# A change to a kernel

A Trainium2 kernel in Tile for eight cores. Each change is traced through the code before it is run; then its result is given, and at the end why.

## The inputs

From the reference program:

~~~python
kernel_name = 'mk_macaron_d1_jaxref_r8_f296b4'
~~~

The reference program's inputs, by name, type and shape, before any split over the cores:

~~~text
L0_attn_x: bfloat16 [4, 512, 128]
L0_attn_wq: bfloat16 [128, 16, 64]
L0_attn_bq: bfloat16 [16, 64]
L0_attn_wk: bfloat16 [128, 16, 64]
L0_attn_bk: bfloat16 [16, 64]
L0_attn_wv: bfloat16 [128, 16, 64]
L0_attn_bv: bfloat16 [16, 64]
L0_attn_wo: bfloat16 [16, 64, 128]
L0_attn_bo: bfloat16 [128]
L0_ffn_gate_w: bfloat16 [128, 8]
L0_ffn_gate_b: bfloat16 [8]
L0_ffn_w1: bfloat16 [8, 128, 512]
L0_ffn_b1: bfloat16 [8, 512]
L0_ffn_w2: bfloat16 [8, 512, 128]
L0_ffn_b2: bfloat16 [8, 128]
L0_ffn_ln_g: bfloat16 [128]
L0_ffn_ln_b: bfloat16 [128]
~~~

## The kernel

This version passes the check below.

~~~python
import concourse.bass as bass
from concourse import mybir
from concourse.libnrt import get_dma_mask_from_physical, logical_to_physical_core_id
AF = mybir.ActivationFunctionType
OP = mybir.AluOpType
BF = mybir.dt.bfloat16
F32 = mybir.dt.float32
ET = mybir.EngineType
EPS_LN = 1e-5
EPS_Z = 1e-6
TEMP = 0.9
NE = 8
def input_shard_spec():
    return {"L0_attn_x": ("core_a", ("core_b", "hbm"), None), "L0_attn_wo": (("core_b", "hbm"), None, None)}
def _route(arm, rank):
    lg = arm.logical
    node = arm.node_id_4
    me = logical_to_physical_core_id(lg, node, trn_type="TRN2")
    dst = logical_to_physical_core_id(lg - lg % 8 + rank, node, trn_type="TRN2")
    mask = get_dma_mask_from_physical(me, dst)
    return dict(pid=dst % 8, routing_id=arm.pa.rid, dma_engine_mask=mask), bin(mask).count("1")
def kernel(tc, ins, outs):
    nc = tc.nc
    V, S, G, T = nc.vector, nc.scalar, nc.gpsimd, nc.tensor
    out = outs[0]
    ins = {k: v[tuple(slice(None) for _ in v.shape)] for k, v in ins.items()}
    nosync = mybir.DependencyInfo(mybir.DependencyClass.NoSync, mybir.DependencyReason.DATA)
    def behind(i, after):
        tc.add_manual_dep(i.ins, after.ins.name, nosync, reason="issue order")
    with (
        tc.sbuf_pool(name="const", bufs=1) as cp,
        tc.sbuf_pool(name="work", bufs=4) as wp,
        tc.sbuf_pool(name="small", bufs=6) as sp,
        tc.psum_pool(name="big", bufs=4) as pbig,
        tc.psum_pool(name="py", bufs=2) as py,
        tc.psum_pool(name="pf", bufs=1) as pf,
        tc.psum_pool(name="pm", bufs=1) as pm,
    ):
        def row_bc(ap, n, p=128):
            return ap.rearrange("(o d) -> o d", o=1).to_broadcast([p, n])
        def ctile(shape, dt, name):
            return cp.tile(shape, dt, name=name)
        x0 = ctile([128, 2, 128], BF, "x0")
        w1s = ctile([128, NE, 512], BF, "w1s")
        w1 = ctile([128, NE, 512], BF, "w1")
        w2 = ctile([128, NE, 4, 128], BF, "w2")
        gwb = ctile([128, 8], BF, "gwb")
        g0b = ctile([128, 8], BF, "g0b")
        b2sb = ctile([8, 128], BF, "b2sb")
        lng_b = ctile([128, 128], BF, "lng_b")
        lnb_b = ctile([128, 128], BF, "lnb_b")
        bo_b = ctile([128, 128], BF, "bo_b")
        bq_r = ctile([64, 128], BF, "bq_r")
        mone = ctile([128, 1], F32, "mone")
        bkv = ctile([128, 512], BF, "bkv")
        wk = ctile([128, 1024], BF, "wk")
        wv = ctile([128, 1024], BF, "wv")
        wq = ctile([128, 1024], BF, "wq")
        wo = ctile([128, 2, 128], BF, "wo")
        wtile = ctile([128, 512], BF, "wtile")
        idf = ctile([128, 128], F32, "idf")
        idb = ctile([128, 128], BF, "idb")
        mt = ctile([128, 128], BF, "mt")
        mhalf = ctile([128, 1], F32, "mhalf")
        xn = ctile([128, 4, 128], F32, "xn")
        ones = ctile([128, 128], BF, "ones")
        dum = ctile([128, 1], F32, "dum")
        gw = ctile([128, 8], F32, "gw")
        gp = ctile([128, 128], F32, "gp")
        lnb_h = ctile([128, 128], F32, "lnb_h")
        ind = ctile([64, 4, 128], BF, "ind")
        selz = ctile([16, 8, 2, 64], BF, "selz")
        ksb = ctile([128, 2, 8, 16], BF, "ksb")
        kvp = ctile([128, 2, 4, 136], BF, "kvp")
        kvr = ctile([128, 2, 4, 136], BF, "kvr")
        kv2 = ctile([128, 2, 2, 128], F32, "kv2")
        kvs = ctile([128, 2, 128], BF, "kvs")
        w2s = ctile([128, 2, 2, 128], BF, "w2s")
        gath = ctile([128, 2, 8, 128], BF, "gath")
        x1 = ctile([128, 2, 128], F32, "x1")
        x2 = ctile([128, 2, 128], F32, "x2")
        x1b = ctile([128, 2, 128], F32, "x1b")
        xo = ctile([128, 2, 128], BF, "xo")
        xaT = ctile([128, 2, 128], BF, "xaT")
        km = ctile([128, 2, 1024], BF, "km")
        vv = ctile([128, 2, 1024], BF, "vv")
        qm = ctile([128, 2, 8, 128], BF, "qm")
        qz = ctile([128, 2, 8, 128], BF, "qz")
        W2 = ctile([128, 2, 8, 128], BF, "W2")
        G.memset(bkv[:], 1.0)
        G.memset(bq_r[:], 1.0)
        P = nc.sync
        def ld_w1(e):
            P.dma_start(out=w1s[:, e:e + 2], in_=ins["L0_ffn_w1"][e:e + 2].rearrange("e d f -> d e f"))
        def ld_w2(e):
            P.dma_start(out=w2[:, e:e + 2], in_=ins["L0_ffn_w2"][e:e + 2].rearrange("e (p j) d -> p e j d", j=4))
        P.dma_start(out=x0[:], in_=ins["L0_attn_x"].rearrange("b p d -> p b d"))
        ld_w1(0)
        P.dma_start(out=w1[127:128], in_=ins["L0_ffn_b1"].rearrange("(o e) f -> o e f", o=1))
        ld_w1(2)
        ld_w2(0)
        ld_w1(4)
        ld_w2(2)
        ld_w1(6)
        ld_w2(4)
        P.dma_start(out=b2sb[:], in_=ins["L0_ffn_b2"])
        ld_w2(6)
        P.dma_start(out=lng_b[:], in_=row_bc(ins["L0_ffn_ln_g"], 128))
        P.dma_start(out=lnb_b[:], in_=row_bc(ins["L0_ffn_ln_b"], 128))
        P.dma_start(out=wk[:], in_=ins["L0_attn_wk"].rearrange("f h d -> f (h d)"))
        P.dma_start(out=bkv[0:33:32], in_=ins["L0_attn_bk"].rearrange("(a h) d -> a (h d)", a=2))
        P.dma_start(out=bkv[64:97:32], in_=ins["L0_attn_bv"].rearrange("(a h) d -> a (h d)", a=2))
        P.dma_start(out=wv[:], in_=ins["L0_attn_wv"].rearrange("f h d -> f (h d)"))
        P.dma_start(out=bo_b[:], in_=row_bc(ins["L0_attn_bo"], 128))
        P.dma_start(out=wq[:], in_=ins["L0_attn_wq"].rearrange("f h d -> f (h d)"))
        bq_f = ins["L0_attn_bq"].rearrange("(c t) d -> c (t d)", t=2)
        P.dma_start(out=bq_r[0:4, :], in_=bq_f[0:4])
        P.dma_start(out=bq_r[32:36, :], in_=bq_f[4:8])
        P.dma_start(out=wo[:], in_=ins["L0_attn_wo"].rearrange("(c t) m f -> (t m) c f", t=2))
        class Blk:
            pass
        last_pow = [None]
        def rstd(mv):
            ve = sp.tile([128, 1], F32, name="ve")
            V.tensor_scalar(ve[:], mv[:, 1:2], EPS_LN, None, op0=OP.add)
            r = sp.tile([128, 1], F32, name="rstd")
            last_pow[0] = G.tensor_tensor(r[:], ve[:], mhalf[:], op=OP.pow)
            return r
        def stats(xap):
            st = sp.tile([128, 6], F32, name="st")
            V.bn_stats(st[:], xap)
            mv = sp.tile([128, 2], F32, name="mv")
            V.bn_aggr(mv[:], st[:])
            return mv, rstd(mv)
        def prep(e, act):
            ps = pbig.tile([128, 512], F32, name="big")
            T.matmul(ps[:], mt[:], w1s[:, e, :], start=True, stop=True)
            if act:
                S.copy(w1[0:127, e], ps[0:127])
            else:
                V.tensor_copy(w1[0:127, e], ps[0:127])
        def normed(k, i, xb, mv, r):
            V.tensor_scalar(xn[:, i, 0:127], xb[:, 0:127], mv[:, 0:1], r[:], op0=OP.subtract, op1=OP.mult)
            k.tp = pm.tile([128, 128], F32, name="m")
            T.transpose(k.tp[:], xn[:, i], idf[:])
            k.xT = wp.tile([128, 128], BF, name="xT")
            V.tensor_copy(k.xT[:], k.tp[:])
            k.xTf = wp.tile([128, 128], F32, name="xTf")
            S.copy(k.xTf[:], k.tp[:])
        def gates(k):
            lg = pm.tile([128, 8], F32, name="m")
            T.matmul(lg[:], k.xTf[:], gw[:], start=True, stop=True)
            yield
            u = sp.tile([128, 8], F32, name="u")
            V.tensor_copy(u[:], lg[:])
            yield
            mx = sp.tile([128, 8], F32, name="mx")
            V.max(mx[:], u[:])
            yield
            a = sp.tile([128, 8], F32, name="a")
            V.scalar_tensor_tensor(a[:], u[:], mx[:, 0:1], u[:], op0=OP.subtract, op1=OP.add)
            yield
            w = sp.tile([128, 8], F32, name="w")
            V.tensor_scalar(w[:], a[:], mx[:, 1:2], None, op0=OP.subtract)
            th = sp.tile([128, 8], F32, name="th")
            S.activation(th[:], w[:], AF.Tanh, scale=0.5 / TEMP)
            yield
            kh = sp.tile([128, 8], F32, name="kh")
            V.tensor_scalar(kh[:], u[:], mx[:, 1:2], 0.5, op0=OP.is_ge, op1=OP.mult)
            yield
            k.p = sp.tile([128, 8], F32, name="p")
            V.scalar_tensor_tensor(k.p[:], th[:], 1.0, kh[:], op0=OP.add, op1=OP.mult)
            k.acc = wp.tile([128, 128], F32, name="acc")
            yield
        def up(k, e):
            k.h = getattr(k, "h", {})
            hps = pbig.tile([128, 4, 128], F32, name="big")
            for j in range(4):
                T.matmul(hps[:, j], w1[:, e, :].rearrange("d (p j) -> d j p", j=4)[:, j, :], k.xT[:], start=True, stop=True, skip_group_check=True)
            k.h[e] = wp.tile([128, 4, 128], BF, name="hT")
            return S.activation(k.h[e][:], hps[:], AF.Gelu)
        def down(k, e, first):
            y = py.tile([128, 128], F32, name="y")
            for j in range(4):
                T.matmul(y[:], k.h[e][:, j], w2[:, e, j], start=(j == 0), stop=(j == 3))
            if first:
                V.tensor_scalar(k.acc[:], y[:], k.p[:, e:e + 1], None, op0=OP.mult)
            else:
                V.scalar_tensor_tensor(k.acc[:], y[:], k.p[:, e:e + 1], k.acc[:], op0=OP.mult, op1=OP.add)
        def pT(k):
            ptp = pm.tile([8, 128], F32, name="m")
            T.transpose(ptp[:], k.p[:], idf[:])
            k.pT = sp.tile([8, 128], BF, name="pT")
            V.tensor_copy(k.pT[:], ptp[:])
        def bias2(k):
            yb = py.tile([128, 128], F32, name="y")
            T.matmul(yb[:], k.pT[:], b2sb[:], start=True, stop=True)
            V.tensor_tensor(k.acc[:], yb[:], k.acc[:], op=OP.add)
        def finish(k, xres, dst):
            xb2 = wp.tile([128, 128], F32, name="xb2")
            G.tensor_tensor(xb2[:], xres, lnb_h[:], op=OP.add)
            mv, r = stats(k.acc[:])
            t = wp.tile([128, 128], F32, name="t")
            V.scalar_tensor_tensor(t[:], k.acc[:], mv[:, 0:1], gp[:], op0=OP.subtract, op1=OP.mult)
            yield
            V.scalar_tensor_tensor(dst, t[:], r[:], xb2[:], op0=OP.mult, op1=OP.add)
        def ln2(b):
            mv, r = stats(x1[:, b])
            G.tensor_tensor(x1b[:, b], x1[:, b], bo_b[:], op=OP.add)
            yield
            xnb = wp.tile([128, 128], BF, name="xnb")
            V.tensor_scalar(xnb[:], x1[:, b], mv[:, 0:1], r[:], op0=OP.subtract, op1=OP.mult)
            yield
            tp = pm.tile([128, 128], BF, name="m")
            T.transpose(tp[:], xnb[:], idb[:])
            V.tensor_copy(xaT[:, b], tp[:])
            yield
        def chain1(k, b):
            yield from finish(k, x0[:, b], x1[:, b])
            yield from ln2(b)
        def exps(ps):
            e = wp.tile([128, 512], BF, name="e")
            S.activation(e[:], ps, AF.Exp, bias=mone[:])
            return e
        def phi(dst, ps, e):
            V.scalar_tensor_tensor(dst, e[:], 1.0, ps, op0=OP.min, op1=OP.max)
        def kvmm(b, gs):
            pss = []
            for g in gs:
                ps = pbig.tile([128, 512], F32, name="big")
                pss.append(ps)
                n = 2 if g < 2 else 1
                T.matmul(ps[:], ones[32 * g:32 * g + n, :], bkv[32 * g:32 * g + n, :], start=True, stop=False, tile_position=(32 * g, 0), skip_group_check=True)
            for i, g in enumerate(gs):
                h = slice((g % 2) * 512, (g % 2) * 512 + 512)
                T.matmul(pss[i][:], xaT[:, b], (wk, wv)[g // 2][:, h], start=False, stop=True, skip_group_check=True)
            return pss
        def qmm(b):
            pss = []
            for h in range(2):
                ps = pbig.tile([128, 4, 128], F32, name="big")
                pss.append(ps)
                T.matmul(ps[:], bq_r[32 * h:32 * h + 5, :], ind[32 * h:32 * h + 5], start=True, stop=False, tile_position=(32 * h, 0), skip_group_check=True)
            for h in range(2):
                for c in range(4 * h, 4 * h + 4):
                    T.matmul(pss[h][:, c % 4], wq[:, c * 128:(c + 1) * 128], xaT[:, b], start=False, stop=True, skip_group_check=True)
            return [ps[:].rearrange("p c t -> p (c t)") for ps in pss]
        def qdst(b, h):
            return qm[:, b, 4 * h:4 * h + 4].rearrange("p c t -> p (c t)")
        def half(h):
            return slice(512 * h, 512 * h + 512)
        def kvacc(b):
            kvps = [py.tile([128, 4, 128], F32, name="y") for h in range(2)]
            for c in range(8):
                s = slice(c * 128, (c + 1) * 128)
                T.matmul(kvps[c // 4][:, c % 4], vv[:, b, s], km[:, b, s], start=True, stop=True, skip_group_check=True)
            ksp = pm.tile([128, 8], F32, name="m")
            for c in range(8):
                T.matmul(ksp[:, c:c + 1], km[:, b, c * 128:(c + 1) * 128], ones[:, 0:1], start=True, stop=True, skip_group_check=True)
            for h in range(2):
                V.tensor_copy(kvp[0:64, b, 2 * h:2 * h + 2, 0:128].rearrange("p q (c d) -> p q c d", c=2), kvps[h][0:64, :, 0:64].rearrange("p (q c) d -> p q c d", q=2))
                S.copy(kvp[64:128, b, 2 * h:2 * h + 2, 0:128].rearrange("p q (c d) -> p q c d", c=2), kvps[h][64:128, :, 64:128].rearrange("p (q c) d -> p q c d", q=2))
            V.tensor_copy(kvp[:, b, :, 128:136], ksp[:].unsqueeze(1).to_broadcast([128, 4, 8]))
        def kvsend(cc, b):
            for arm in tc.SwitchCoreId([ET.Pool], n=256):
                rank = arm.logical % 8
                tot = 0
                for d in (1, 2, 3, 0):
                    q = (rank + d) % 4
                    rt, n = _route(arm, rank // 4 * 4 + q)
                    tot += n
                    cc.remote_dma(kvr[:, b, rank % 4], kvp[:, b, q], remote_sem=cc.sems[b], **rt)
                cc.wait_inc(cc.sems[b], tot, acquire=[kvr[:, b]])
        def ksums(b):
            for t in range(2):
                r = slice(64 * t, 64 * t + 64)
                with nc.allow_low_precision("bf16 matmul operand"):
                    V.tensor_reduce(ksb[r, b].rearrange("p c h -> p (c h)")[:, t:127 + t:18], kvr[r, b, :, 128:136].rearrange("p s c -> p c s"), axis=mybir.AxisListType.X, op=OP.add)
        def kvsum(b):
            V.tensor_tensor(kv2[:, b], kvr[:, b, 0:2, 0:128], kvr[:, b, 2:4, 0:128], op=OP.add)
            V.tensor_tensor(kvs[:, b], kv2[:, b, 0], kv2[:, b, 1], op=OP.add)
        def w2mm(b):
            w2p = pm.tile([128, 2, 128], F32, name="m")
            for c in range(2):
                for t in range(2):
                    r = slice(64 * t, 64 * t + 64)
                    T.matmul(w2p[r, c], kvs[r, b, 64 * c:64 * c + 64], wo[r, c], start=True, stop=True, tile_position=(64 * t, 64 * t), skip_group_check=True)
            S.copy(w2s[:, b], w2p[:])
        def w2send(cc, b):
            for arm in tc.SwitchCoreId([ET.Pool], n=256):
                rank = arm.logical % 8
                tot = 0
                for d in (1, 2, 3, 0):
                    rt, n = _route(arm, rank // 4 * 4 + (rank + d) % 4)
                    tot += n
                    cc.remote_dma(W2[:, b, 2 * (rank % 4):2 * (rank % 4) + 2], w2s[:, b], remote_sem=cc.sems[4 + b], **rt)
                cc.wait_inc(cc.sems[4 + b], tot, acquire=[W2[:, b]])
        def zfac(b):
            den = pm.tile([128, 16], F32, name="m")
            for c in range(8):
                T.matmul(den[:], qm[:, b, c], ksb[:, b, c], start=(c == 0), stop=(c == 7))
            yield
            de = sp.tile([128, 16], F32, name="de")
            V.tensor_scalar(de[:], den[:], EPS_Z, None, op0=OP.add)
            z = sp.tile([128, 16], F32, name="z")
            V.reciprocal(z[:], de[:])
            zp = pm.tile([16, 128], F32, name="m")
            T.transpose(zp[:], z[:], idf[:])
            yield
            zT = sp.tile([16, 128], BF, name="zT")
            V.tensor_copy(zT[:], zp[:])
            zrs = []
            for h in range(2):
                zr = pbig.tile([128, 4, 128], F32, name="big")
                for c in range(4 * h, 4 * h + 4):
                    T.matmul(zr[:, c % 4], selz[:, c].rearrange("p t d -> p (t d)"), zT[:], start=True, stop=True, skip_group_check=True)
                zrs.append(zr)
            yield
            for h in range(2):
                V.tensor_tensor(qz[:, b, 4 * h:4 * h + 4], qm[:, b, 4 * h:4 * h + 4], zrs[h][:], op=OP.mult)
                yield
        def attn_out(b):
            at = py.tile([128, 128], F32, name="y")
            for c in range(8):
                T.matmul(at[:], qz[:, b, c], W2[:, b, c], start=(c == 0), stop=(c == 7))
            V.tensor_tensor(x2[:, b], at[:], x1b[:, b], op=OP.add)
        def run(g):
            for _ in g:
                pass
        def fill(n):
            ps = pf.tile([128, 512], F32, name="f")
            for _ in range(n):
                T.matmul(ps[:], wtile[:, 0:128], wtile[:], start=True, stop=True, skip_group_check=True)
        def step(g, n=1):
            for _ in range(n):
                next(g, None)
        with tc.manual_schedule(engines={ET.DVE, ET.Activation, ET.PE}):
            V.memset(idf[:], 0.0)
            i0 = G.affine_select(out=idf[:], in_=idf[:], pattern=[[-1, 128]], compare_op=OP.not_equal, fill=1.0, base=0, channel_multiplier=1)
            V.memset(wtile[:], 0.0)
            V.memset(dum[:], 0.0)
            S.activation(dum[:], dum[:], AF.Gelu)
            V.memset(mhalf[:], -0.5)
            V.memset(xn[:, :, 127:128], 1.0)
            V.memset(ones[:], 1.0)
            V.memset(g0b[:], 0.0)
            V.memset(mone[:], -1.0)
            V.tensor_copy(idb[:], idf[:])
            i1 = G.affine_select(out=mt[:], in_=idb[:], pattern=[[0, 128]], compare_op=OP.not_equal, fill=-1.0, base=-127, channel_multiplier=1)
            behind(G.dma_start(out=gwb[0:127], in_=ins["L0_ffn_gate_w"][0:127, :]), i0)
            behind(G.dma_start(out=g0b[0:127], in_=ins["L0_ffn_gate_w"][127:128, :].to_broadcast([127, 8])), i0)
            behind(G.dma_start(out=gwb[127:128], in_=ins["L0_ffn_gate_b"].rearrange("(o e) -> o e", o=1)), i0)
            V.memset(gath[:], 0.0)
            with tc.collective(replica_groups=[list(range(8))], shared_outs=[kvr[:], W2[:], gath[:]], sems=6) as cc:
                fill(9)
                kA, kB = Blk(), Blk()
                mA, rA = stats(x0[:, 0])
                mB, rB = stats(x0[:, 1])
                behind(G.memset(selz[:], 1.0), last_pow[0])
                G.affine_select(out=selz[:], in_=selz[:], pattern=[[-2, 8], [-1, 2], [0, 64]], compare_op=OP.is_equal, fill=0.0, base=0, channel_multiplier=1)
                behind(G.memset(ksb[:], 0.0), last_pow[0])
                behind(G.memset(ind[:], 1.0), last_pow[0])
                for g in (0, 32):
                    G.affine_select(out=ind[g:g + 4], in_=ind[g:g + 4], pattern=[[-1, 4], [0, 128]], compare_op=OP.is_equal, fill=0.0, base=0, channel_multiplier=1)
                prep(0, True)
                prep(1, True)
                normed(kA, 0, x0[:, 0], mA, rA)
                normed(kB, 1, x0[:, 1], mB, rB)
                V.tensor_tensor(gw[:], gwb[:], g0b[:], op=OP.subtract)
                gA, gB = gates(kA), gates(kB)
                chA, chB = chain1(kA, 0), chain1(kB, 1)
                seq = [(kA, 0), (kA, 1), (kB, 0), (kA, 2), (kB, 1), (kA, 3), (kB, 2)] + [(kA, e) for e in range(4, 8)] + [(kB, e) for e in range(3, 8)]
                preps = {0: (2, False), 1: (3, True), 3: (4, False), 5: (5, True), 6: (6, False), 7: (7, False)}
                def ffn(seq, hooks):
                    done = set()
                    LA = 2
                    for i in range(len(seq) + LA):
                        if i < len(seq):
                            up(*seq[i])
                        for f in hooks.get(i, ()):
                            f()
                        if i >= LA:
                            k, e = seq[i - LA]
                            down(k, e, id(k) not in done)
                            done.add(id(k))
                def consts():
                    V.tensor_scalar(gp[:], lng_b[:], 0.5, None, op0=OP.mult)
                    V.tensor_scalar(lnb_h[:], lnb_b[:], 0.5, None, op0=OP.mult)
                hooks = {}
                def hook(i, *fs):
                    hooks.setdefault(i, []).extend(fs)
                hook(0, lambda: prep(2, False), lambda: step(gA), lambda: step(gB))
                hook(1, lambda: prep(3, True), lambda: [step(g) for _ in range(6) for g in (gA, gB)])
                hook(2, lambda: prep(4, False))
                hook(4, lambda: prep(5, True))
                hook(5, lambda: prep(6, False))
                hook(6, lambda: prep(7, False))
                hook(9, lambda: pT(kA), lambda: pT(kB))
                hook(8, lambda: consts())
                hook(10, lambda: bias2(kA))
                hook(13, lambda: step(chA), lambda: bias2(kB))
                hook(14, lambda: step(chA))
                hook(15, lambda: step(chA))
                ffn(seq, hooks)
                step(chA)
                ka = kvmm(0, (0, 1))
                va = kvmm(0, (2, 3))
                eka = [exps(ka[h][:]) for h in range(2)]
                for h in range(2):
                    S.copy(vv[:, 0, half(h)], va[h][:])
                step(chB)
                phi(km[:, 0, half(0)], ka[0][:], eka[0])
                step(chB)
                phi(km[:, 0, half(1)], ka[1][:], eka[1])
                fill(3)
                kvacc(0)
                kvsend(cc, 0)
                step(chB)
                qa = qmm(0)
                eqa = [exps(qa[h]) for h in range(2)]
                step(chB)
                kb = kvmm(1, (0, 1))
                ekb = [exps(kb[h][:]) for h in range(2)]
                phi(qdst(0, 0), qa[0], eqa[0])
                phi(qdst(0, 1), qa[1], eqa[1])
                vb = kvmm(1, (2, 3))
                for h in range(2):
                    S.copy(vv[:, 1, half(h)], vb[h][:])
                phi(km[:, 1, half(0)], kb[0][:], ekb[0])
                ksums(0)
                kvsum(0)
                phi(km[:, 1, half(1)], kb[1][:], ekb[1])
                fill(2)
                w2mm(0)
                w2send(cc, 0)
                kvacc(1)
                kvsend(cc, 1)
                zA = zfac(0)
                step(zA, 2)
                qb = qmm(1)
                eqb = [exps(qb[h]) for h in range(2)]
                step(zA, 3)
                fill(2)
                attn_out(0)
                kA, kB = Blk(), Blk()
                mA, rA = stats(x2[:, 0])
                phi(qdst(1, 0), qb[0], eqb[0])
                phi(qdst(1, 1), qb[1], eqb[1])
                ksums(1)
                kvsum(1)
                w2mm(1)
                w2send(cc, 1)
                fill(4)
                normed(kA, 2, x2[:, 0], mA, rA)
                gA = gates(kA)
                zB = zfac(1)
                fA, fB = finish(kA, x2[:, 0], xo[:, 0]), finish(kB, x2[:, 1], xo[:, 1])
                def store(b):
                    for arm in tc.SwitchCoreId([ET.Pool], n=256):
                        rank = arm.logical % 8
                        rt, n = _route(arm, 0)
                        cc.remote_dma(gath[:, b, rank], xo[:, b], remote_sem=cc.sems[2 + b], **rt)
                        if b == 1 and rank == 0:
                            tot = 0
                            me = logical_to_physical_core_id(arm.logical, arm.node_id_4, trn_type="TRN2")
                            for s in range(8):
                                src = logical_to_physical_core_id(arm.logical + s, arm.node_id_4, trn_type="TRN2")
                                tot += bin(get_dma_mask_from_physical(src, me)).count("1")
                            for i in range(2):
                                cc.wait_inc(cc.sems[2 + i], tot, acquire=[gath[:, i]])
                hooks = {}
                def frontB():
                    kB.mv, kB.r = stats(x2[:, 1])
                hook(1, lambda: run(gA), lambda: step(zB))
                hook(2, lambda: step(zB))
                hook(3, lambda: step(zB, 3), lambda: pT(kA))
                hook(4, lambda: attn_out(1), lambda: bias2(kA))
                hook(5, lambda: frontB())
                hook(7, lambda: normed(kB, 3, x2[:, 1], kB.mv, kB.r))
                hook(8, lambda: run(gB2()))
                hook(11, lambda: step(fA))
                hook(13, lambda: step(fA), lambda: store(0), lambda: pT(kB))
                hook(14, lambda: bias2(kB))
                def gB2():
                    return gates(kB)
                seq = [(kA, e) for e in range(8)] + [(kB, e) for e in range(8)]
                ffn(seq, hooks)
                run(fB)
                store(1)
        o = out.rearrange("b (q p) d -> b p q d", q=4)
        for b in range(2):
            for a in range(2):
                (nc.sync, nc.scalar)[a].dma_start(out=o[2 * a + b], in_=gath[:, b, 4 * a:4 * a + 4])
~~~

## The check

Each version is built for the chip and then run in the instruction-level simulator with its race detector on. The run must end, and the outputs must be finite and agree with the reference within bounds. A version can fail by a data race, a semaphore race, a deadlock, NaN or inf, wrong values, a read of memory that it has not written, or a refusal by the build. The simulator fills memory that was never written with NaN and refuses most reads of bytes that still belong to an earlier tile. Tile gives a tile its slot at its first write; tiles of one tag take their slots in the order in which the code first writes them, while other ready work may be reordered; a deadlock over slots is found when the kernel is built.

## Change 1, to the kernel above

~~~diff
--- before.py
+++ after.py
@@ -87,8 +87,7 @@
         qm = ctile([128, 2, 8, 128], BF, "qm")
         qz = ctile([128, 2, 8, 128], BF, "qz")
         W2 = ctile([128, 2, 8, 128], BF, "W2")
-        G.memset(bkv[:], 1.0)
-        G.memset(bq_r[:], 1.0)
+        late = [G.memset(bkv[:], 1.0), G.memset(bq_r[:], 1.0)]
         P = nc.sync
         def ld_w1(e):
             P.dma_start(out=w1s[:, e:e + 2], in_=ins["L0_ffn_w1"][e:e + 2].rearrange("e d f -> d e f"))
@@ -356,6 +355,8 @@
                 kA, kB = Blk(), Blk()
                 mA, rA = stats(x0[:, 0])
                 mB, rB = stats(x0[:, 1])
+                for m in late:
+                    behind(m, last_pow[0])
                 behind(G.memset(selz[:], 1.0), last_pow[0])
                 G.affine_select(out=selz[:], in_=selz[:], pattern=[[-2, 8], [-1, 2], [0, 64]], compare_op=OP.is_equal, fill=0.0, base=0, channel_multiplier=1)
                 behind(G.memset(ksb[:], 0.0), last_pow[0])
@@ -369,8 +370,7 @@
                 V.tensor_tensor(gw[:], gwb[:], g0b[:], op=OP.subtract)
                 gA, gB = gates(kA), gates(kB)
                 chA, chB = chain1(kA, 0), chain1(kB, 1)
-                seq = [(kA, 0), (kA, 1), (kB, 0), (kA, 2), (kB, 1), (kA, 3), (kB, 2)] + [(kA, e) for e in range(4, 8)] + [(kB, e) for e in range(3, 8)]
-                preps = {0: (2, False), 1: (3, True), 3: (4, False), 5: (5, True), 6: (6, False), 7: (7, False)}
+                seq = [(kA, 0), (kA, 1), (kB, 0), (kA, 2), (kB, 1)] + [(kA, e) for e in range(3, 8)] + [(kB, e) for e in range(2, 8)]
                 def ffn(seq, hooks):
                     done = set()
                     LA = 2
@@ -392,17 +392,18 @@
                 hook(0, lambda: prep(2, False), lambda: step(gA), lambda: step(gB))
                 hook(1, lambda: prep(3, True), lambda: [step(g) for _ in range(6) for g in (gA, gB)])
                 hook(2, lambda: prep(4, False))
-                hook(4, lambda: prep(5, True))
-                hook(5, lambda: prep(6, False))
+                hook(3, lambda: prep(5, True))
+                hook(4, lambda: prep(6, False))
                 hook(6, lambda: prep(7, False))
-                hook(9, lambda: pT(kA), lambda: pT(kB))
-                hook(8, lambda: consts())
+                hook(7, lambda: consts())
+                hook(8, lambda: pT(kA), lambda: pT(kB))
                 hook(10, lambda: bias2(kA))
-                hook(13, lambda: step(chA), lambda: bias2(kB))
+                hook(12, lambda: step(chA))
+                hook(13, lambda: bias2(kB))
                 hook(14, lambda: step(chA))
-                hook(15, lambda: step(chA))
+                hook(16, lambda: step(chA))
+                hook(17, lambda: step(chA))
                 ffn(seq, hooks)
-                step(chA)
                 ka = kvmm(0, (0, 1))
                 va = kvmm(0, (2, 3))
                 eka = [exps(ka[h][:]) for h in range(2)]
@@ -412,46 +413,48 @@
                 phi(km[:, 0, half(0)], ka[0][:], eka[0])
                 step(chB)
                 phi(km[:, 0, half(1)], ka[1][:], eka[1])
-                fill(3)
+                fill(6)
                 kvacc(0)
                 kvsend(cc, 0)
                 step(chB)
+                fill(1)
                 qa = qmm(0)
                 eqa = [exps(qa[h]) for h in range(2)]
                 step(chB)
                 kb = kvmm(1, (0, 1))
                 ekb = [exps(kb[h][:]) for h in range(2)]
+                fill(2)
                 phi(qdst(0, 0), qa[0], eqa[0])
                 phi(qdst(0, 1), qa[1], eqa[1])
                 vb = kvmm(1, (2, 3))
+                ksums(0)
+                kvsum(0)
+                zA = zfac(0)
+                step(zA)
+                w2mm(0)
+                w2send(cc, 0)
                 for h in range(2):
                     S.copy(vv[:, 1, half(h)], vb[h][:])
+                fill(2)
+                step(zA)
                 phi(km[:, 1, half(0)], kb[0][:], ekb[0])
-                ksums(0)
-                kvsum(0)
+                fill(1)
+                step(zA)
                 phi(km[:, 1, half(1)], kb[1][:], ekb[1])
+                step(zA, 2)
                 fill(2)
-                w2mm(0)
-                w2send(cc, 0)
                 kvacc(1)
                 kvsend(cc, 1)
-                zA = zfac(0)
-                step(zA, 2)
-                qb = qmm(1)
-                eqb = [exps(qb[h]) for h in range(2)]
-                step(zA, 3)
                 fill(2)
                 attn_out(0)
                 kA, kB = Blk(), Blk()
                 mA, rA = stats(x2[:, 0])
+                qb = qmm(1)
+                eqb = [exps(qb[h]) for h in range(2)]
                 phi(qdst(1, 0), qb[0], eqb[0])
+                fill(5)
+                normed(kA, 2, x2[:, 0], mA, rA)
                 phi(qdst(1, 1), qb[1], eqb[1])
-                ksums(1)
-                kvsum(1)
-                w2mm(1)
-                w2send(cc, 1)
-                fill(4)
-                normed(kA, 2, x2[:, 0], mA, rA)
                 gA = gates(kA)
                 zB = zfac(1)
                 fA, fB = finish(kA, x2[:, 0], xo[:, 0]), finish(kB, x2[:, 1], xo[:, 1])
@@ -471,10 +474,11 @@
                 hooks = {}
                 def frontB():
                     kB.mv, kB.r = stats(x2[:, 1])
-                hook(1, lambda: run(gA), lambda: step(zB))
-                hook(2, lambda: step(zB))
-                hook(3, lambda: step(zB, 3), lambda: pT(kA))
-                hook(4, lambda: attn_out(1), lambda: bias2(kA))
+                hook(1, lambda: run(gA), lambda: ksums(1), lambda: kvsum(1))
+                hook(2, lambda: w2mm(1), lambda: w2send(cc, 1), lambda: step(zB))
+                hook(3, lambda: step(zB, 2), lambda: pT(kA))
+                hook(4, lambda: step(zB, 2), lambda: bias2(kA))
+                hook(5, lambda: attn_out(1))
                 hook(5, lambda: frontB())
                 hook(7, lambda: normed(kB, 3, x2[:, 1], kB.mv, kB.r))
                 hook(8, lambda: run(gB2()))
~~~

### Trace

1. Diff, hunk by hunk.
 - The `bkv` and `bq_r` memsets are kept in `late`.
 - After both `stats(x0…)`, `late` gets NoSync edges to `last_pow[0]`.
 - The first `seq` is reordered; the unused `preps` goes.
 - Hooks of the first `ffn` move (prep, `consts`, `pT`, `chA`), and the trailing `step(chA)` goes.
 - The attention middle is reordered: `ksums/kvsum(0)`, `zfac(0)`, `w2mm/w2send(0)` come earlier, `qmm(1)` later, with more `fill`. Tags: `big` (4), `y` (2), `m` (1), `f` (1), `e` (4).
 - `ksums/kvsum/w2mm/w2send(1)` move into hooks 1 and 2 of the second `ffn`; `zB` and `attn_out(1)` move to later hooks there, 2 to 5.

2. Late memsets: can the edge form a cycle? The chain is memset `bkv` → sync DMAs into `bkv` → `kvmm`. The pow needs `ve`, from `bn_stats` on `x0`, and `mhalf`. `x0` is the first DMA on `P`, ahead of the `bkv` loads. DVE work before `ve` reads `idf`, and its `G.affine_select` needs no `bkv`. Loads behind `bkv` (`wv`, `bo_b`, `wq`, `bq_r`, `wo`) feed only attention or `x1b`. The memset-to-DMA overlap is a normal tracked dependency and stays. The edge points to an instruction written later; `add_manual_dep` takes a name and the edge is drawn at compile time, so nothing printed refuses it. Acyclic.

3. First `ffn` order: A0 A1 B0 A2 B1 A3 A4 A5 A6 A7 B2…B7, 16 entries, i from 0 to 17. Is each `w1[:, e]` prepared in time? prep 2 at hook 0, used at i=3; prep 3 at 1, used at 5; 4 at 2, used at 6; 5 at 3, used at 7; 6 at 4, used at 8; 7 at 6, used at 9. Hooks run after that trip's `up`, and every use is in a later trip. Every pair occurs once.

4. Gates and accumulators. Seven yields: one step at hook 0, six at hook 1, so `p` and `acc` exist before the first down at i=2. B0 sits at index 2, so its `first` down is at i=4; `bias2(kB)` at 13 adds to an initialised `acc`. `bias2(kA)` at 10 follows `pT` at 8.

5. Does `step(chA)` at 12 read a complete `acc`? A7 is at index 9 and its down is in trip 11. Hook 12 is later, and `bias2(kA)` was at 10. `lnb_h` and `gp` come from `consts` at 7. The chain has four pieces: stats and `t`; `x1` plus `ln2` stats; `xnb`; transpose and `xaT`. Steps at 12, 14, 16, 17 give four, and trip 17 exists since `range(18)`. So `xaT[:, 0]` is written before `kvmm(0, …)`. `chB` still has four steps, the first after B7's down in trip 17. Nothing is lost with the removed call.

6. Middle, tag `big`, four slots. `ka`, `va` take four; `vv` copies and `phi km` free them. `qa` two, `kb` two. `vb` needs `qa` freed by `phi(qdst(0, …))`, which precede `ksums(0)` on DVE. `zr` in the third `zA` step needs two: the `vb` copies on ACT free them, ahead of anything on ACT that needs `zr`. `qmm(1)` follows both `qz` products, written by `step(zA, 2)`. No wait points backwards.

7. Tag `m`, one slot: `step(zA)` writes `den`, then `w2mm(0)` writes `w2p` before the code reads `den`. Does that lock? `w2p` waits for `den`'s reader, the `de` instruction on DVE. DVE order there is `ksums(0)`, `kvsum(0)`, `de`; `de` needs only `den`, already ahead on PE. Then `w2mm`, the ACT copy of `w2p`, and `zp` after the fills. `zp` waits for that copy; ACT has only earlier work before it, last the `eqa` and `ekb` exps. The PE order den, w2mm, fill, zp resolves one at a time.

8. `zA` counts: five pieces (den; zp; zr; qz half 0; qz half 1), steps 1+1+1+2 = 5. `den` reads `qm[:, 0]` after both phi calls and `ksb[:, 0]` after `ksums(0)`. `attn_out(0)` reads a full `qz` and `W2[:, 0]`, acquired by the wait in `w2send(cc, 0)`.

9. `kvacc(1)` needs `vv[:, 1]` and both `km[:, 1]` halves: copies and phis all precede it. Its two `y` tiles are evacuated before `at` needs one. Tag `e`: `eka`, `eqa`, then `ekb` reuses slots that `phi km(0)` frees earlier on DVE; `eqb` comes after the `qa` phis.

10. Could a DVE wait on received data stop the sender on a peer? `ksums(0)` waits for `kvr[:, 0]`; each peer's `kvp[:, 0]` is made by `kvacc(0)`, earlier in its own DVE, ACT and PE order. `w2send(0)` and `kvsend(1)` keep their Pool order. The semaphores 0, 1, 4, 5 each still have one send round and one wait.

11. Second `ffn`. Hook 1: `run(gA)`, then `ksums(1)`, `kvsum(1)` read `kvr[:, 1]`, sent before. Hook 2: `w2mm(1)`, `w2send`, `den`. `m` goes lg, w2p, den, zp, pTp; each has its reader ahead of any blocked instruction. Hook 3 takes two `zB` steps (zp; zr), hook 4 two (qz), 1+2+2 = 5. `zr` holds two `big` slots through `up` at i=4, leaving two that Gelu frees. `attn_out(1)` at 5 follows complete `qz` and `W2[:, 1]`; the list runs it before `frontB`, which reads `x2[:, 1]`.

12. Pool: does `w2send(1)` with its wait block the pow that feeds it? `w2s[:, 1]` lies on PE behind `up(A0)`, hence behind `normed(kA)` and its pow. The pow is written first and ready first; the later `frontB` pow needs `W2[:, 1]` anyway. `store(0)` at 13 follows the second `fA` step.

13. PSUM: banks 4+2+1+1 = 8, unchanged. Extra fills write only `pf`, with no reader. The PSUM page of the Trainium skill says matmul writes land in issue order, so `start=True` fills cannot disturb other banks. `w2mm` uses row tiles 0 and 64 on different quadrants, so the row-tile warning about one bank × quadrant is not met.

14. Weighing: no data race, lost write or wrong count was found. The riskiest access is `w2p` taking `m` while `den` is unread, closed by `V.tensor_scalar(de[:], den[:], …)` being next on DVE. Some doubt remains over the forward manual edge. The forecast is a pass.

Verdict before the run: it passes the check (chance of passing: 82 in 100).

### Result

The version passed the check.

## Why change 1 passed

A near version deadlocked:

~~~text
concourse.bass_interp.DeadlockException: Deadlock detected!
Tile m_6011 (needed by I-6012, InstMatmult from kernel.py::191) is waiting for a slot of tag 'm' (without tag= or offset=, a tile's tag is its name) of pool 'pm' (bufs=1); all of that tag's slots are held by m_6009.
If the tiles on a line above must be live at the same time, raise bufs= for their tag or give some of them another tag.
Core 0, ins I-6014, InstTensorCopy from kernel.py::193 deadlocked waiting for instruction I-6012, InstMatmult from kernel.py::191 to complete in instruction I-6014
[cut]
~~~

From that version to this one:

~~~diff
--- before.py
+++ after.py
@@ -477,6 +477,6 @@
                 hook(1, lambda: run(gA), lambda: ksums(1), lambda: kvsum(1))
                 hook(2, lambda: w2mm(1), lambda: w2send(cc, 1), lambda: step(zB))
-                hook(3, lambda: step(zB, 1), lambda: pT(kA))
-                hook(4, lambda: step(zB, 3), lambda: bias2(kA))
+                hook(3, lambda: step(zB, 2), lambda: pT(kA))
+                hook(4, lambda: step(zB, 2), lambda: bias2(kA))
                 hook(5, lambda: attn_out(1))
                 hook(5, lambda: frontB())
~~~

The place where the near version broke is the single slot of tag `m` in pool `pm` (`bufs=1`) across hooks 2 to 4 of the second `ffn`. `zfac` writes `zp` into `m` just before its second yield. The reader that frees it, `V.tensor_copy(zT[:], zp[:])`, comes only in the third piece. `pT` then takes `m` for `ptp`, and its `V.tensor_copy(k.pT[:], ptp[:])` sits on DVE, whose order is fixed by `manual_schedule`.

Here hook 2 runs piece one. Hook 3 runs `step(zB, 2)`, so the `zT` copy precedes the `pT` copy on DVE, and `ptp` gets the slot.

The near version had `step(zB, 1)` in hook 3. `zp` was still unread when `pT(kA)` was written, and the `zT` copy came in hook 4, behind the `pT` copy. The message fits: `m_6011`, needed by I-6012, is `ptp` (I-6014 is the copy that waits for it); `m_6009`, the holder, is `zp`, the `m` tile that the code writes just before `ptp`.

`w2mm(0)` also takes `m` while `den` is unread, but its reader `S.copy(w2s[:, b], w2p[:])` is on ACT, so DVE reaches `de` unblocked.

The rule comes from the code's written order and the message: in a fixed engine order, the read that frees a slot must not stand behind an instruction that needs the slot's next tile.

On a chip. No chip run of this version is shown, and a pass in the simulator leaves that open.

The trace in hindsight. Step 11 decided it: it set out the order of tag `m` and counted `zB` as 1+2+2 = 5 pieces, with `zp` and `zr` in hook 3. It also said "each has its reader ahead of any blocked instruction", which is true, but did not name the `zT` copy that carries this. Step 14 instead ranked `w2p` over unread `den` as the riskiest access; step 7 had closed that soundly.

No step's conclusion proved false here. Step 13 gave the wrong reason for a true one: the fills leave other banks alone because a `start=True` matmul writes, and clears the written-bits of, only its own bank, which issue order does not show.

The result settles step 14's doubt over the forward manual edge: the build accepts it. Step 2's acyclicity argument rested on the printed code, with the builder's acceptance left open.

To carry over. When generator steps are moved between hooks under a fixed engine order and a one-slot tag, check that the piece which reads a tile is written before the same engine's next instruction that depends on the tag's following tile.
